# A change to a kernel

A Trainium2 kernel in Tile. Each change is traced through the code before it is run; then its result is given, and at the end why.

## The inputs

From the reference program:

~~~python
kernel_name = 'mk_seq_postln_d1_jaxref_r4_7253f3'
~~~

The reference program's inputs, by name, type and shape:

~~~text
L0_attn_x: float32 [8, 1024, 256]
L0_attn_Wq: float32 [256, 256]
L0_attn_bq: float32 [256]
L0_attn_Wk: float32 [256, 256]
L0_attn_bk: float32 [256]
L0_attn_Wv: float32 [256, 256]
L0_attn_bv: float32 [256]
L0_attn_Wo: float32 [256, 256]
L0_attn_bo: float32 [256]
L0_attn_ln_g: float32 [256]
L0_attn_ln_b: float32 [256]
L0_ffn_ln1_g: float32 [256]
L0_ffn_ln1_b: float32 [256]
L0_ffn_w1: float32 [1024, 256]
L0_ffn_b1: float32 [1024]
L0_ffn_ln2_g: float32 [1024]
L0_ffn_ln2_b: float32 [1024]
L0_ffn_w2: float32 [256, 1024]
L0_ffn_b2: float32 [256]
~~~

## The kernel

This version passes the check below.

~~~python
from contextlib import ExitStack
import concourse.bass as bass
import concourse.tile as tile
from concourse import mybir
from concourse.masks import make_identity
from concourse._compat import with_exitstack
F32 = mybir.dt.float32
I32 = mybir.dt.int32
F32R = mybir.dt.float32r
AF = mybir.ActivationFunctionType
ALU = mybir.AluOpType
AX = mybir.AxisListType
P = 128
EPS = 1e-5
XBUFS = 9
BANKS = {"tp": 1, "w": 3, "ph": 2, "pf": 2}
LAG = 6
RING = 10
ROUND = 12582912.0
@with_exitstack
def attn_ffn_postln_kernel(
    ctx: ExitStack,
    tc: tile.TileContext,
    x: bass.AP,
    wqkv: bass.AP,
    wo: bass.AP,
    w1: bass.AP,
    w2: bass.AP,
    rows: bass.AP,
    cols: bass.AP,
    out: bass.AP,
):
    nc = tc.nc
    B, N, C = x.shape
    HID = w1.shape[1]
    D = 16
    H = C // D
    KC = C // P
    HC = HID // P
    NT = N // P
    G = 4
    NB = NT // G
    TB = G * P
    const = ctx.enter_context(tc.tile_pool(name="const", bufs=1))
    xpool = ctx.enter_context(tc.tile_pool(name="xpool", bufs=XBUFS))
    small = ctx.enter_context(tc.tile_pool(name="small", bufs=4))
    big = ctx.enter_context(tc.tile_pool(name="big", bufs=1))
    ps = ctx.enter_context(tc.tile_pool(name="ps", bufs=2, space=bass.MemoryType.PSUM))
    wqkv_sb = const.tile([P, KC, 3 * C], F32, name="wqkv_sb")
    wo_sb = const.tile([P, KC, C], F32, name="wo_sb")
    t1 = const.tile([P, KC, HID], F32R, name="t1")
    t2 = const.tile([P, HC, C + 2], F32R, name="t2")
    rows_sb = const.tile([P, 3, C], F32, name="rows_sb")
    cols_sb = const.tile([P, cols.shape[1]], F32, name="cols_sb")
    blocks = [(b, g) for b in range(B) for g in range(NB)]
    xs = {}
    def of_block(dram, i):
        b, g = blocks[i]
        return dram[b].rearrange("(p t) c -> p t c", p=P)[:, g * G : (g + 1) * G, :]
    def load(i):
        if i < len(blocks):
            xs[i] = xpool.tile([P, G, C], F32, tag="x", name=f"x_{i}")
            nc.sync.dma_start(xs[i], of_block(x, i))
    w3 = wqkv.rearrange("(k p) o -> p k o", p=P)
    bkv = const.tile([P, 2 * KC], F32, name="bkv")
    b1 = const.tile([P, HC], F32, name="b1")
    load(0)
    nc.scalar.dma_start(wqkv_sb[:, :, C : 2 * C], w3[:, :, C : 2 * C])
    with nc.allow_non_contiguous_dma("vectors of 512 and 1024"):
        nc.gpsimd.dma_start(bkv, rows[C : 3 * C].rearrange("(i p) -> p i", p=P))
    nc.sync.dma_start(wqkv_sb[:, :, 0:C], w3[:, :, 0:C])
    nc.gpsimd.dma_start(rows_sb[:, 0, :], rows[0:C].partition_broadcast(P))
    load(1)
    nc.sync.dma_start(cols_sb, cols)
    nc.sync.dma_start(wo_sb, wo.rearrange("(k p) o -> p k o", p=P))
    nc.sync.dma_start(wqkv_sb[:, :, 2 * C :], w3[:, :, 2 * C :])
    load(2)
    nc.sync.dma_start(
        rows_sb[:, 1:3, :].rearrange("p a c -> p (a c)"),
        rows[3 * C : 5 * C].partition_broadcast(P),
    )
    with nc.allow_non_contiguous_dma("vectors of 512 and 1024"):
        nc.sync.dma_start(b1, rows[5 * C :].rearrange("(i p) -> p i", p=P))
    bq_b, bo_b, b2_b = rows_sb[:, 0, :], rows_sb[:, 1, :], rows_sb[:, 2, :]
    ln_g, ln_b = cols_sb[:, 0:2], cols_sb[:, 2:4]
    ln1_g, ln1_b = cols_sb[:, 4:6], cols_sb[:, 6:8]
    ln2_g, ln2_b = cols_sb[:, 8:16], cols_sb[:, 16:24]
    ident = const.tile([P, P], F32, name="ident")
    make_identity(nc, ident)
    ones = const.tile([P, P], F32, name="ones")
    nc.vector.memset(ones, 1.0)
    mhalf = const.tile([P, 2 * G], F32, name="mhalf")
    nc.vector.memset(mhalf, -0.5)
    pick = const.tile([2, 2, P], F32, name="pick")
    for i in range(2):
        nc.vector.tensor_scalar(pick[:, i, :], ones[:2, :], ident[:2, i : i + 1], None, ALU.mult)
    mask = const.tile([P, P], F32, name="mask")
    nc.gpsimd.memset(mask, 1.0)
    mask3 = mask.rearrange("p (h d) -> p h d", d=D)
    nc.gpsimd.affine_select(
        out=mask3, in_=mask3, compare_op=ALU.is_ge, fill=0.0, base=0,
        pattern=[[-D, P // D], [0, D]], channel_multiplier=1,
    )
    nc.gpsimd.affine_select(
        out=mask3, in_=mask3, compare_op=ALU.is_ge, fill=0.0, base=D - 1,
        pattern=[[D, P // D], [0, D]], channel_multiplier=-1,
    )
    def finish_all(steps):
        while True:
            try:
                next(steps)
            except StopIteration as end:
                return end.value
    def power(v, name):
        n = v.shape[1]
        y = small.tile([P, 2 * G], F32, tag="ny", name=f"ny_{name}")[:, :n]
        t = small.tile([P, 2 * G], F32, tag="nt", name=f"nt_{name}")[:, :n]
        nc.gpsimd.tensor_tensor(y, v, mhalf[:, :n], ALU.pow)
        yield LAG
        nc.vector.tensor_tensor(t, y, y, ALU.mult)
        yield
        nc.vector.scalar_tensor_tensor(t, t, -0.5, v, ALU.mult, ALU.mult)
        yield
        nc.vector.scalar_tensor_tensor(y, t, 1.5, y, ALU.add, ALU.mult)
        return y
    gs1 = const.tile([P, KC], F32, name="gs1")
    inv2 = const.tile([P, 1], F32, name="inv2")
    bh = const.tile([P, HC], F32, name="bh")
    shift = const.tile([P, 1], F32, name="shift")
    gm = const.tile([P, HC], F32, name="gm")
    g2sum = const.tile([P, C], F32, name="g2sum")
    bout = const.tile([P, C], F32, name="bout")
    w1s, w2s = (
        [big.tile([P, 2 * TB], F32, tag="u", bufs=RING, name=f"{name}_{i}") for i in range(2)]
        for name in ("w1", "w2")
    )
    for k in range(KC):
        nc.sync.dma_start(w1s[k], w1[k * P : (k + 1) * P, :])
    load(3)
    for k in range(2):
        nc.sync.dma_start(
            w2s[k].rearrange("p (j c) -> p j c", c=C),
            w2.rearrange("(j p) c -> p j c", p=P)[:, 4 * k : 4 * k + 4, :],
        )
    for i in range(4, XBUFS):
        load(i)
    def quantise(parts, t_sb, inv, name):
        part = small.tile([P, 2], F32, tag="part", name=f"part_{name}")
        for i, w in enumerate(parts):
            yield
            size = big.tile([P, 2 * TB], F32, tag="u", bufs=RING, name=f"size_{name}_{i}")
            nc.scalar.activation(size, w, AF.Abs, accum_out=part[:, i : i + 1])
        yield
        one = small.tile([P, 1], F32, tag="one", name=f"one_{name}")
        nc.vector.tensor_reduce(one, part, AX.X, ALU.add)
        yield
        total = ps.tile([P, TB], F32, tag="tp", bufs=1, name=f"total_{name}")
        nc.tensor.matmul(total[:, 0:1], ones, one, start=True, stop=True)
        mean = small.tile([P, 1], F32, tag="mean", name=f"mean_{name}")
        nc.vector.tensor_scalar(mean, total[:, 0:1], 1.0 / (C * HID), 1e-5, ALU.mult, ALU.max)
        scale = small.tile([P, 1], F32, tag="scale", name=f"scale_{name}")
        nc.vector.reciprocal(scale, mean)
        nc.vector.reciprocal(inv, scale)
        for i, w in enumerate(parts):
            yield
            nc.scalar.activation(w, w, AF.Copy, scale=scale)
            yield
            for c in range(0, 2 * TB, TB):
                piece = w[:, c : c + TB]
                nc.vector.tensor_scalar(piece, piece, 1.0, ROUND, ALU.min, ALU.add)
                nc.vector.tensor_scalar(t_sb(i, c), piece, -ROUND, -1.0, ALU.add, ALU.max)
                yield
    def rows_of(w, vecs, n, name):
        m = vecs(0).shape[1]
        pr = ps.tile([P, TB], F32, tag="tp", bufs=1, name=f"pr_{name}")
        for j in range(n):
            nc.tensor.matmul(pr[:m, :C], vecs(j), w(j), start=(j == 0), stop=(j == n - 1))
        row = big.tile([P, TB], F32, tag="u", bufs=RING, name=f"row_{name}")[:m, :C]
        nc.vector.tensor_copy(row, pr[:m, :C])
        yield
        pb = ps.tile([P, 2, C], F32, tag="tp", bufs=1, name=f"pb_{name}")
        for i in range(m):
            nc.tensor.matmul(
                pb[:, i, :], pick[:m, i, :], row, start=(i == 0), stop=(i == m - 1),
                skip_group_check=True,
            )
        return pb
    def prepare1():
        inv1 = const.tile([P, 1], F32, name="inv1")
        yield from quantise(w1s, lambda k, c: t1[:, k, c : c + TB], inv1, "w1")
        nc.vector.tensor_scalar(gs1, ln1_g, inv1, None, ALU.mult)
        yield
        pb = ps.tile([P, TB], F32, tag="tp", bufs=1, name="pb1")
        for j in range(HC):
            for k in range(KC):
                nc.tensor.matmul(
                    pb[:, j : j + 1], t1[:, k, j * P : (j + 1) * P].bitcast(F32),
                    ln1_b[:, k : k + 1], start=(j == 0 and k == 0),
                    stop=(j == HC - 1 and k == KC - 1), skip_group_check=True,
                )
        nc.vector.scalar_tensor_tensor(bh, pb[:, 0:HC], inv1, b1, ALU.mult, ALU.add)
    def prepare2():
        yield from quantise(w2s, lambda i, c: t2[:, 4 * i + c // C : 4 * i + c // C + 2, :C], inv2, "w2")
        yield
        gb = cols_sb[:, 8:24].rearrange("p (v j) -> p v j", v=2)
        pg = yield from rows_of(
            lambda j: t2[:, j, :C].bitcast(F32), lambda j: gb[:, :, j], HC, "2"
        )
        nc.vector.tensor_copy(g2sum, pg[:, 0, :])
        nc.vector.scalar_tensor_tensor(bout, pg[:, 1, :], inv2, b2_b, ALU.mult, ALU.add)
        yield
        power = const.tile([P, HC], F32, name="power")
        nc.vector.tensor_scalar(
            power.bitcast(I32), ln2_g.bitcast(I32), -0x800000, None, ALU.bitwise_and
        )
        nc.vector.tensor_scalar(
            gm.bitcast(I32), ln2_g.bitcast(I32), 0x7FFFFF, 0x3F800000,
            ALU.bitwise_and, ALU.bitwise_or,
        )
        inv = const.tile([P, HC], F32, name="inv_gm")
        nc.vector.reciprocal(inv, gm)
        nc.vector.tensor_copy(t2[:, :, C], inv)
        nc.vector.tensor_tensor(t2[:, :, C + 1], inv, t2[:, :, C].bitcast(F32), ALU.subtract)
        for j in range(HC):
            if j % 2 == 0:
                yield
            nc.vector.tensor_scalar(
                t2[:, j, :C], t2[:, j, :C].bitcast(F32), power[:, j : j + 1], None, ALU.mult
            )
    rs2_all = const.tile([P, B * NT], F32, name="rs2_all")
    wo_c = const.tile([P, KC, C], F32, name="wo_c")
    crow = const.tile([P, C], F32, name="crow")
    def prepare0():
        yield
        pc = yield from rows_of(
            lambda k: wo_sb[:, k, :], lambda k: ln_b[:, k : k + 1], KC, "0"
        )
        nc.vector.tensor_tensor(crow, pc[:, 0, :], bo_b, ALU.add)
        yield
        pm = ps.tile([P, TB], F32, tag="tp", bufs=1, name="ps_mean")
        for k in range(KC):
            nc.vector.tensor_scalar(
                wo_c[:, k, :], wo_sb[:, k, :], ln_g[:, k : k + 1], None, ALU.mult
            )
            nc.tensor.matmul(
                pm[:, 0:C], ones, wo_c[:, k, :], start=(k == 0), stop=(k == KC - 1)
            )
        for k in range(KC):
            nc.vector.scalar_tensor_tensor(
                wo_c[:, k, :], pm[:, 0:C], -1.0 / C, wo_c[:, k, :], ALU.mult, ALU.add
            )
    order = ctx.enter_context(tc.manual_schedule())
    xT, q, qT, ekT, ek, pa = {}, {}, {}, {}, {}, {}
    es, mb, z, mx, a0, aT, sT, sm = {}, {}, {}, {}, {}, {}, {}, {}
    ys, mvo = {}, {}
    def x_of(i):
        return xs[i]
    at = ["tp"]
    def bank(name):
        return ps.tile([P, TB], F32, tag=at[0], bufs=BANKS[at[0]], name=name)
    def turned(dst, src, k, name):
        pt = bank(name)
        for t in range(G):
            nc.tensor.transpose(pt[:, t * P : (t + 1) * P], src[:, t, k * P : (k + 1) * P], ident)
        nc.scalar.copy(dst, pt)
    def turn_x(i, k):
        if i >= len(blocks):
            return
        if k == 0:
            xT[i] = big.tile([P, KC, TB], F32, tag="xT", bufs=2, name=f"xT_{i}")
        turned(xT[i][:, k, :], x_of(i), k, f"ptx_{i}_{k}")
    def keys(i, c):
        b, g = blocks[i]
        if g == 0 and c == 0:
            mb[b] = small.tile([P, NB, KC], F32, tag="mb", name=f"mb_{b}")
            z[b] = small.tile([P, NB, KC], F32, tag="z", name=f"z_{b}")
        if c == 0:
            mx[i] = small.tile([P, KC], F32, tag="mx", name=f"mx_{i}")
            ekT[i] = []
        pk = ps.tile([P, TB], F32, tag="w", bufs=3, name=f"pk_{i}_{c}")
        for k in range(KC):
            nc.tensor.matmul(
                pk, wqkv_sb[:, k, C + c * P : C + (c + 1) * P], xT[i][:, k, :],
                start=(k == 0), stop=(k == KC - 1),
            )
        nc.vector.tensor_reduce(mx[i][:, c : c + 1], pk, AX.X, ALU.max)
        ekT[i].append(pk)
    def keys_bias(i):
        b, g = blocks[i]
        nb = small.tile([P, KC], F32, tag="nb", name=f"nb_{i}")
        nc.vector.tensor_tensor(mb[b][:, g, :], mx[i], bkv[:, 0:KC], ALU.add)
        more(1)
        nc.vector.tensor_tensor(nb, bkv[:, 0:KC], mb[b][:, g, :], ALU.subtract)
        mx[i] = nb
    def keys_exp(i):
        b, g = blocks[i]
        dst = big.tile([P, KC, TB], F32, tag="ekT", name=f"ekT_{i}")
        for c in range(KC):
            nc.scalar.activation(
                dst[:, c, :], ekT[i][c], AF.Exp, bias=mx[i][:, c : c + 1],
                accum_out=z[b][:, g, c : c + 1],
            )
        ekT[i] = dst
    def turn_keys(i, t):
        if t == 0:
            ek[i] = big.tile([P, G, C], F32, tag="ek", name=f"ek_{i}")
        pt = bank(f"pte_{i}_{t}")
        for n in range(2):
            for c in range(KC):
                nc.tensor.transpose(
                    pt[:, (n * KC + c) * P : (n * KC + c + 1) * P],
                    ekT[i][:, c, (t + n) * P : (t + n + 1) * P], ident,
                )
        nc.scalar.copy(ek[i][:, t : t + 2, :].rearrange("p t c -> p (t c)"), pt)
    def queries(i, t):
        if t == 0:
            q[i] = big.tile([P, G, C], F32, tag="q", bufs=2, name=f"q_{i}")
        pq = ps.tile([P, 2, C], F32, tag="w", bufs=3, name=f"pq_{i}_{t}")
        for n in range(2):
            for k in range(KC):
                nc.tensor.matmul(
                    pq[:, n, :], xT[i][:, k, (t + n) * P : (t + n + 1) * P],
                    wqkv_sb[:, k, 0:C], start=(k == 0), stop=(k == KC - 1),
                )
        nc.vector.tensor_tensor(
            q[i][:, t : t + 2, :], pq, bq_b.unsqueeze(1).to_broadcast([P, 2, C]), ALU.add
        )
    def heads(i):
        return q[i].rearrange("p t (h d) -> p (t h) d", d=D)
    def queries_max(i):
        qm = small.tile([P, G * H], F32, tag="qm", bufs=2, name=f"qm_{i}")
        nc.vector.tensor_reduce(qm, heads(i), AX.X, ALU.max)
        nc.gpsimd.tensor_tensor(
            heads(i), heads(i), qm.unsqueeze(2).to_broadcast([P, G * H, D]), ALU.subtract
        )
    def queries_exp(i):
        nc.scalar.activation(heads(i), heads(i), AF.Exp)
    def queries_sum(i):
        rq = small.tile([P, G * H], F32, tag="rq", bufs=2, name=f"rq_{i}")
        nc.vector.tensor_reduce(rq, heads(i), AX.X, ALU.add)
        more(1)
        nc.vector.reciprocal(rq, rq)
        nc.gpsimd.tensor_tensor(
            heads(i), heads(i), rq.unsqueeze(2).to_broadcast([P, G * H, D]), ALU.mult
        )
    def turn_queries(i, k):
        if not 0 <= i < len(blocks):
            return
        if k == 0:
            qT[i] = big.tile([P, KC, TB], F32, tag="qT", bufs=2, name=f"qT_{i}")
        turned(qT[i][:, k, :], q[i], k, f"ptq_{i}_{k}")
    def keys_x(i, c):
        if c == 0:
            pa[i] = ps.tile([P, KC, C], F32, tag="w", bufs=3, name=f"pa_{i}")
        for t in range(G):
            nc.tensor.matmul(
                pa[i][:, c, :], ek[i][:, t, c * P : (c + 1) * P], x_of(i)[:, t, :],
                start=(t == 0), stop=(t == G - 1),
            )
    def blocks_sum(b):
        m = small.tile([P, KC], F32, tag="m", name=f"m_{b}")
        nc.vector.tensor_tensor(m, mb[b][:, 0, :], mb[b][:, 1, :], ALU.max)
        e = small.tile([P, NB, KC], F32, tag="e", name=f"e_{b}")
        more(1)
        nc.vector.tensor_tensor(
            e, mb[b], m.unsqueeze(1).to_broadcast([P, NB, KC]), ALU.subtract
        )
        nc.scalar.activation(e, e, AF.Exp)
        es[b] = e, m
    def blocks_weights(b):
        e, m = es[b]
        nc.vector.tensor_tensor(z[b], z[b], e, ALU.mult)
        more(1)
        nc.vector.tensor_tensor(m, z[b][:, 0, :], z[b][:, 1, :], ALU.add)
        more(1)
        nc.vector.reciprocal(m, m)
        more(1)
        nc.vector.tensor_tensor(e, e, m.unsqueeze(1).to_broadcast([P, NB, KC]), ALU.mult)
    def first_block(b):
        e, _ = es[b]
        for c in range(KC):
            nc.scalar.activation(
                a0[b][:, c, :], a0[b][:, c, :], AF.Copy, scale=e[:, 0, c : c + 1]
            )
    def second_block(b):
        e, _ = es[b]
        for c in range(KC):
            nc.vector.scalar_tensor_tensor(
                a0[b][:, c, :], pa[2 * b + 1][:, c, :], e[:, 1, c : c + 1], a0[b][:, c, :],
                ALU.mult, ALU.add,
            )
    def state_turn(b):
        pt = bank(f"pta_{b}")
        for k in range(KC):
            for c in range(KC):
                nc.tensor.transpose(
                    pt[:, (k * KC + c) * P : (k * KC + c + 1) * P],
                    a0[b][:, c, k * P : (k + 1) * P], ident,
                )
        aT[b] = big.tile([P, KC, C], F32, tag="aT", name=f"aT_{b}")
        nc.scalar.copy(aT[b].rearrange("p k c -> p (k c)"), pt)
    def state_values(b):
        pst = bank(f"pst_{b}")
        sT[b] = big.tile([P, KC, P], F32, tag="sT", name=f"sT_{b}")
        for c in range(KC):
            for k in range(KC):
                nc.tensor.matmul(
                    pst[:, c * P : (c + 1) * P],
                    wqkv_sb[:, k, 2 * C + c * P : 2 * C + (c + 1) * P],
                    aT[b][:, k, c * P : (c + 1) * P], start=(k == 0), stop=(k == KC - 1),
                )
        for c in range(KC):
            nc.vector.scalar_tensor_tensor(
                sT[b][:, c, :], pst[:, c * P : (c + 1) * P], bkv[:, KC + c : KC + c + 1],
                mask, ALU.add, ALU.mult,
            )
    def state_out(b, c):
        if c == 0:
            sm[b] = big.tile([P, KC, P + C], F32, tag="sm", name=f"sm_{b}")
        pm = bank(f"psm_{b}_{c}")
        s0, m0 = (0, P) if c == 0 else (C, 0)
        nc.tensor.transpose(pm[:, s0 : s0 + P], sT[b][:, c, :], ident)
        nc.tensor.matmul(
            pm[:, m0 : m0 + C], sT[b][:, c, :], wo_c[:, c, :], start=True, stop=True
        )
        nc.scalar.copy(sm[b][:, c, :], pm[:, 0 : P + C])
    def attend(i, t):
        if not 0 <= i < len(blocks):
            return
        b, g = blocks[i]
        if t == 0:
            mvo[i] = small.tile([P, G, 2], F32, tag="mvo", name=f"mvo_{i}")
            ys[i] = big.tile([P, G, C], F32, tag="y", bufs=3, name=f"y_{i}")
        po = bank(f"po_{i}_{t}")
        for c in range(KC):
            nc.tensor.matmul(
                po[:, c * P : c * P + P + C], qT[i][:, c, t * P : (t + 1) * P],
                sm[b][:, c, :], start=(c == 0), stop=(c == KC - 1), skip_group_check=True,
            )
        o = big.tile([P, KC, P], F32, tag="o", bufs=4, name=f"o_{i}_{t}")
        nc.scalar.copy(o, po.rearrange("p (i c) -> p i c", c=P)[:, 0:4:3, :])
        nc.scalar.copy(ys[i][:, t, :], po[:, P : P + C])
        st = small.tile([P, 6], F32, tag="sto", name=f"sto_{i}_{t}")
        def rest():
            nc.vector.bn_stats(st, o.rearrange("p i c -> p (i c)"))
            yield
            nc.vector.bn_aggr(mvo[i][:, t, :], st)
        soon.append([rest(), 0])
    def norm(i):
        v = small.tile([P, 2 * NT], F32, tag="nv", name=f"nvo_{i}")[:, :G]
        nc.vector.tensor_scalar(v, mvo[i][:, :, 1], EPS, None, ALU.add)
        rs = yield from power(v, f"o_{i}")
        yield
        mv = small.tile([P, G, 2], F32, tag="mvy", name=f"mvy_{i}")
        for t in range(G):
            x_t = x_of(i)[:, t, :]
            nc.vector.scalar_tensor_tensor(
                x_t, ys[i][:, t, :], rs[:, t : t + 1], x_t, ALU.mult, ALU.add
            )
            yield
            st = small.tile([P, 6], F32, tag="st", name=f"st_y_{i}_{t}")
            nc.vector.bn_stats(st, x_t)
            yield
            nc.vector.bn_aggr(mv[:, t, :], st)
            yield
        v = small.tile([P, 2 * NT], F32, tag="nv", name=f"nvy_{i}")[:, : 2 * G]
        nc.vector.tensor_scalar(v[:, :G], mv[:, :, 1], EPS, None, ALU.add)
        yield
        nc.vector.tensor_scalar(v[:, G:], mv[:, :, 1], 1.0 + EPS, EPS * EPS, ALU.mult, ALU.add)
        rs = yield from power(v, f"y_{i}")
        yield
        sh = small.tile([P, G], F32, tag="shy", name=f"shy_{i}")
        nc.vector.scalar_tensor_tensor(sh, mv[:, :, 0], -1.0, rs[:, :G], ALU.mult, ALU.mult)
        rs2 = rs2_all[:, i * G : (i + 1) * G]
        yield
        nc.vector.tensor_tensor(rs2, rs[:, G:], rs[:, :G], ALU.mult)
        yield
        nc.vector.tensor_tensor(rs2, rs2, v[:, :G], ALU.mult)
        for t in range(G):
            applies.append((x_of(i)[:, t, :], sh[:, t : t + 1], rs[:, t : t + 1]))
    h0, hT, ph, u, sq, sqs, sums, sn, pf, mv, rs, sc, ms, zs = ({} for _ in range(14))
    def enter(i):
        h0[i] = big.tile([P, G, C], F32, tag="h0", name=f"h0_{i}")
        rs2 = rs2_all[:, i * G : (i + 1) * G]
        nc.gpsimd.tensor_tensor(
            h0[i], x_of(i), rs2.unsqueeze(2).to_broadcast([P, G, C]), ALU.mult
        )
        nc.gpsimd.dma_start(
            x_of(i), bout.unsqueeze(1).to_broadcast([P, G, C]), accum_op=ALU.add
        )
    def turn_input(i, k):
        if k == 0:
            tag = "xT" if i == len(blocks) - 2 else "hT"
            hT[i] = [
                big.tile([P, KC, TB], F32R, tag=tag, bufs=2, name=f"hT_{i}_{n}") for n in range(2)
            ]
        pt = bank(f"pth_{i}_{k}")
        for t in range(G):
            nc.tensor.transpose(
                pt[:, t * P : (t + 1) * P], h0[i][:, t, k * P : (k + 1) * P], ident
            )
        gain, (hi, lo) = gs1[:, k : k + 1], hT[i]
        nc.scalar.activation(hi[:, k, :], pt, AF.Copy, scale=gain)
        nc.vector.scalar_tensor_tensor(
            lo[:, k, :], pt, gain, hi[:, k, :].bitcast(F32), ALU.mult, ALU.subtract
        )
    held = small.tile([P, HC], F32, tag="held", bufs=1, name="held")
    def make_shift():
        one = small.tile([P, 1], F32, tag="one", name="one_shift")
        nc.scalar.activation(held, bh, AF.Gelu, accum_out=one)
        pk = ps.tile([P, TB], F32, tag="tp", bufs=1, name="pshift")
        nc.tensor.matmul(pk[:, 0:1], ones, one, start=True, stop=True)
        nc.vector.tensor_scalar(shift, pk[:, 0:1], -1.0 / HID, None, ALU.mult)
    def hidden(n):
        i, j = n // HC, n % HC
        ph[n] = ps.tile([P, TB], F32, tag="ph", bufs=2, name=f"ph_{n}")
        for s in range(2):
            for k in range(KC):
                nc.tensor.matmul(
                    ph[n], t1[:, k, j * P : (j + 1) * P], hT[i][s][:, k, :],
                    start=(s == 0 and k == 0), stop=(s == 1 and k == KC - 1),
                )
        nc.scalar.activation(ph[n], ph[n], AF.Gelu, bias=bh[:, j : j + 1])
        u[n] = big.tile([P, 2, TB], F32R, tag="u", bufs=RING, name=f"u_{n}")
        nc.scalar.activation(u[n][:, 0, :], ph[n], AF.Copy, scale=gm[:, j : j + 1])
        if n == 0:
            make_shift()
        if j == 0:
            sums[i] = big.tile([P, 2, TB], F32, tag="sums", bufs=2, name=f"sums_{i}")
        if j % 2 == 0:
            sq[i] = sums[i] if j == 0 else big.tile(
                [P, 2, TB], F32, tag="sq", bufs=2, name=f"sq_{n}"
            )
        sqs[n] = sq[i][:, j % 2, :]
        nc.scalar.activation(sqs[n], ph[n], AF.Square, bias=shift)
    def lower(n):
        i, j = n // HC, n % HC
        nc.vector.scalar_tensor_tensor(
            u[n][:, 1, :], ph[n], gm[:, j : j + 1], u[n][:, 0, :].bitcast(F32),
            ALU.mult, ALU.subtract,
        )
        if i < len(blocks) - 2:
            if j % 2 == 1 and j > 1:
                nc.gpsimd.dma_start(sums[i], sq[i], accum_op=ALU.add)
        elif j > 0:
            add_squares(n - 1)
            if j == HC - 1:
                add_squares(n)
    def add_squares(n):
        i, j = n // HC, n % HC
        if j > 0:
            nc.vector.tensor_tensor(sums[i][:, 0, :], sums[i][:, 0, :], sqs[n], ALU.add)
    def sum_halves(i):
        if i >= len(blocks) - 2:
            return
        nc.gpsimd.dma_start(sums[i][:, 0, :], sums[i][:, 1, :], accum_op=ALU.add)
    def sum_squares(i):
        pq = bank(f"psq_{i}").rearrange("p (t c) -> p t c", t=G)
        for t in range(G):
            nc.tensor.transpose(pq[:, t, :], sums[i][:, 0, t * P : (t + 1) * P], ident)
        sn[i] = small.tile([P, G], F32, tag="sn", name=f"sn_{i}")
        nc.vector.tensor_reduce(sn[i], pq, AX.X, ALU.add)
    def product(n, m):
        i, j = n // HC, n % HC
        if j == 0:
            tag = "w" if m == 1 and i > len(blocks) - 4 else "pf"
            pf[i, m] = [
                ps.tile([P, TB], F32, tag=tag, bufs=BANKS[tag], name=f"pf_{i}_{2 * m + t}")[:, : C + 2]
                for t in range(2)
            ]
        for t in range(2):
            for s in range(2):
                nc.tensor.matmul(
                    pf[i, m][t], u[n][:, s, (2 * m + t) * P : (2 * m + t + 1) * P], t2[:, j, :],
                    start=(j == 0 and s == 0), stop=(j == HC - 1 and s == 1),
                )
        if j == HC - 1:
            if m == 0:
                while behind:
                    more(1)
                zs[i] = big.tile([P, G, C + 2], F32, tag="z", name=f"z_{i}")
            for t in range(2):
                nc.scalar.copy(zs[i][:, 2 * m + t, :], pf[i, m][t])
            if i == len(blocks) - 1:
                (later if m else behind).append([rest(i, (2 * m, 2 * m + 2)), 0])
    def scales(i, tiles):
        lo, hi = tiles
        n = G if lo == 0 and i > 0 else 0
        v = small.tile([P, 2 * G], F32, tag="nv", name=f"nv_f_{i}_{lo}")[:, : n + hi - lo]
        if n:
            nc.vector.tensor_scalar(v[:, :n], mv[i - 1][:, :, 1], EPS, None, ALU.add)
            yield
        total = small.tile([P, G], F32, tag="total", name=f"total_{i}_{lo}")[:, : hi - lo]
        nc.vector.tensor_reduce(total, zs[i][:, lo:hi, C : C + 2], AX.X, ALU.add)
        yield
        dev = small.tile([P, G], F32, tag="dev", name=f"dev_{i}_{lo}")[:, : hi - lo]
        nc.vector.tensor_scalar(dev, total, 1.0 / HID, shift, ALU.mult, ALU.add)
        yield
        nc.vector.scalar_tensor_tensor(dev, dev, -1.0, dev, ALU.mult, ALU.mult)
        yield
        nc.vector.scalar_tensor_tensor(
            v[:, n:], sn[i][:, lo:hi], 1.0 / HID, dev, ALU.mult, ALU.add
        )
        yield
        nc.vector.tensor_scalar(v[:, n:], v[:, n:], EPS, EPS, ALU.add, ALU.max)
        r = yield from power(v, f"f_{i}_{lo}")
        if n:
            rs[i - 1] = r[:, :n]
        yield
        if lo == 0:
            sc[i] = small.tile([P, G], F32, tag="sc", name=f"sc_{i}")
            ms[i] = small.tile([P, G], F32, tag="ms", name=f"ms_{i}")
        nc.vector.tensor_scalar(sc[i][:, lo:hi], r[:, n:], inv2, None, ALU.mult)
        yield
        nc.vector.scalar_tensor_tensor(
            ms[i][:, lo:hi], total, -1.0 / HID, sc[i][:, lo:hi], ALU.mult, ALU.mult
        )
    def rest(i, tiles):
        lo, hi = tiles
        yield from scales(i, tiles)
        if lo == 0:
            if i > 0:
                finish(i - 1, rs[i - 1])
            mv[i] = small.tile([P, G, 2], F32, tag="mvf", name=f"mvf_{i}")
        for t in range(lo, hi):
            x_t = x_of(i)[:, t, :]
            yield
            nc.vector.scalar_tensor_tensor(
                x_t, zs[i][:, t, :C], sc[i][:, t : t + 1], x_t, ALU.mult, ALU.add
            )
            yield
            nc.vector.scalar_tensor_tensor(x_t, g2sum, ms[i][:, t : t + 1], x_t, ALU.mult, ALU.add)
        for t in range(lo, hi):
            st = small.tile([P, 6], F32, tag="st", name=f"st_f_{i}_{t}")
            yield
            nc.vector.bn_stats(st, x_of(i)[:, t, :])
            yield
            nc.vector.bn_aggr(mv[i][:, t, :], st)
        if i == len(blocks) - 1:
            yield
            v = small.tile([P, 2 * G], F32, tag="nv", name=f"nv_last_{lo}")[:, : hi - lo]
            nc.vector.tensor_scalar(v, mv[i][:, lo:hi, 1], EPS, None, ALU.add)
            r = yield from power(v, f"last_{lo}")
            sh = small.tile([P, G], F32, tag="sh", name=f"sh_{i}_{lo}")[:, : hi - lo]
            nc.vector.scalar_tensor_tensor(sh, mv[i][:, lo:hi, 0], -1.0, r, ALU.mult, ALU.mult)
            for t in range(lo, hi):
                x_t = x_of(i)[:, t, :]
                nc.scalar.activation(
                    x_t, x_t, AF.Identity, bias=sh[:, t - lo : t - lo + 1],
                    scale=r[:, t - lo : t - lo + 1],
                )
            nc.sync.dma_start(of_block(out, i)[:, lo:hi, :], x_of(i)[:, lo:hi, :])
    def finish(i, rs):
        sh = small.tile([P, G], F32, tag="sh", name=f"sh_{i}")
        nc.vector.scalar_tensor_tensor(sh, mv[i][:, :, 0], -1.0, rs, ALU.mult, ALU.mult)
        for t in range(G):
            x_t = x_of(i)[:, t, :]
            nc.gpsimd.tensor_scalar(
                x_t, x_t, rs[:, t : t + 1], sh[:, t : t + 1], ALU.mult, ALU.add
            )
        nc.sync.dma_start(of_block(out, i), x_of(i))
        load(i + XBUFS)
    def preparations():
        yield from prepare0()
        yield from prepare1()
        yield from prepare2()
    prep, applies = preparations(), []
    soon, behind, later = [], [], []
    low = []
    def more(n):
        for _ in range(n):
            done = False
            for queue in (soon, behind, later):
                while queue and not done:
                    steps, wait = queue[0]
                    if wait > 0:
                        break
                    wait = next(steps, soon)
                    if wait is soon:
                        queue.pop(0)
                        continue
                    queue[0][1] = wait or 0
                    done = True
                if done:
                    break
            passed()
    def passed():
        for queue in (soon, behind, later):
            if queue:
                queue[0][1] -= 1
    def apply(n):
        for _ in range(n):
            if applies:
                x_t, sh, rs = applies.pop(0)
                nc.scalar.activation(x_t, x_t, AF.Identity, bias=sh, scale=rs)
    ORDER = {
        "early": """
            q0 m q2 qm m k0 m st0 k1 kb m st1/w m p m st2 tq0 st3/w m p m ke bs tx0 m a/w m
            tq1/ph a/w p m tx1/ph a/w m te0 qe en m te2/ph m x0 m qs bw p a/w m ti0/tp m x1 cr m
            ti1/ph m
        """,
        "mid": """
            H q0 m H q2 qm m H A k0 m st0 sq/w H A k1 kb m H A st1/w m p H A m st2 H A tq0 st3/w
            m p H A m ke bs tx0 m a/w A m tq1/ph a/w p A m tx1/ph a/w m te0 qe en B m B te2/ph m
            B x0 m qs bw p B a/w m B ti0/tp B m x1 cr m B ti1/ph B m sh
        """,
        "16": """
            H m H m H A m st0 sq/w H A m H A st1/w m p H A m st2 H A tq0 st3/w m p H A m m a/w
            a/w A m tq1/ph a/w a/w p A m a/w a/w m en B m B m B m p B a/w a/w m B ti0/tp B m m B
            ti1/ph B m sh
        """,
        "17": """
            m4 H m4 H sq m4 H A B m4 H A B m4 H A B m4 H A B p en m4 H A B p m4 H A B p m4 A B m4
            A B sh ti0 m4 ti1 m4
        """,
        "18": """
            m4 H m4 H sq m4 H A B m4 H A B m4 H A B m4 H A B p en m4 H A B p m4 H A B p m4 A B m4
            A B sh ti0 m4 ti1 m4
        """,
        "19": """
            m4 H m4 H sq m4 H A B m4 H A B m4 H A B m4 H A B p en m4 H A B p m4 H A sh sq/w B p m4 A B m4 A B ti0 m4 ti1 m4
        """,
        "20": """
            m8 m8
        """,
    }
    count = dict.fromkeys(("H", "A", "B", "sh", "sq", "a", "tq", "en", "ti"), 0)
    def turn(what, n, parts=1):
        k = count[what]
        count[what] += k < n * parts
        return (k // parts, k % parts) if k < n * parts else None
    def piece(what, i):
        NBL, CHUNKS = len(blocks), len(blocks) * HC
        real = i < NBL
        b, g = i // NB, i % NB
        state = g == 0 and 0 < b <= B
        if what == "H":
            one = turn("H", CHUNKS)
            if one:
                assert count["ti"] >= (one[0] // HC + 1) * KC
                hidden(one[0])
                if low:
                    lower(low.pop())
                low.append(one[0])
        elif low:
            lower(low.pop())
        if what in ("A", "B"):
            one = turn(what, CHUNKS)
            if one:
                product(one[0], "AB".index(what))
        elif what[0] == "m":
            more(int(what[1:] or 4))
            next(prep, None)
        elif what == "p":
            apply(1)
        elif what in ("q0", "q2") and real:
            queries(i, int(what[1]))
        elif what == "qm" and real:
            queries_max(i)
        elif what == "qe" and real:
            queries_exp(i)
        elif what == "qs" and real:
            queries_sum(i)
        elif what in ("k0", "k1") and real:
            keys(i, int(what[1]))
        elif what == "kb" and real:
            keys_bias(i)
        elif what == "ke" and real:
            keys_exp(i)
        elif what == "bs" and real and g == 1:
            blocks_sum(b)
        elif what == "bw" and real and g == 1:
            blocks_weights(b)
        elif what in ("te0", "te2") and real:
            turn_keys(i, int(what[2]))
        elif what in ("x0", "x1") and real:
            keys_x(i, int(what[1]))
        elif what == "cr" and real:
            if g == 0:
                a0[b] = big.tile([P, KC, C], F32, tag="a0", bufs=2, name=f"a0_{b}")
                nc.scalar.copy(a0[b], pa[i])
            else:
                first_block(b)
                second_block(b)
            nc.gpsimd.dma_start(
                x_of(i), crow.unsqueeze(1).to_broadcast([P, G, C]), accum_op=ALU.add
            )
        elif what in ("tx0", "tx1"):
            turn_x(i + 1, int(what[2]))
        elif what[:2] == "tq" and i > 0:
            one = turn("tq", NBL, KC)
            if one:
                turn_queries(*one)
        elif what == "st0" and state:
            state_turn(b - 1)
        elif what == "st1" and state:
            state_values(b - 1)
        elif what in ("st2", "st3") and state:
            state_out(b - 1, int(what[2]) - 2)
        elif what == "a" and i > 1:
            one = turn("a", NBL, G)
            if one:
                assert count["tq"] >= (one[0] + 1) * KC
                attend(*one)
                if one[1] == G - 1:
                    later.append([norm(one[0]), 0])
        elif what == "en" and i > 2:
            one = turn("en", NBL)
            if one:
                while later and len(applies) < G:
                    more(1)
                apply(G)
                enter(one[0])
        elif what[:2] == "ti" and i > 2:
            one = turn("ti", NBL, KC)
            if one:
                n = one[0]
                assert count["en"] > n and count["H"] >= (n if n < NBL - 2 else n - 1) * HC
                turn_input(*one)
        elif what == "sh" and i > 3:
            one = turn("sh", NBL)
            if one:
                assert count["H"] - len(low) >= (one[0] + 1) * HC
                sum_halves(one[0])
        elif what == "sq" and i > 4:
            one = turn("sq", NBL)
            if one:
                n = one[0]
                assert count["sh"] > n
                sum_squares(n)
                if n < NBL - 1:
                    assert count["B"] >= (n + 1) * HC
                    behind.append([rest(n, (0, G)), 0])
    turn_x(0, 0)
    turn_x(0, 1)
    last = len(blocks)
    for i in range(last + 5):
        names = {last + k: str(16 + k) for k in range(5)}
        for what in ORDER[names.get(i, "early" if i < 4 else "mid")].split():
            what, _, tag = what.partition("/")
            at[0] = tag or "tp"
            piece(what, i)
        if i == 3:
            for _ in prep:
                pass
    assert all(n == len(blocks) * {"H": HC, "A": HC, "B": HC, "a": G, "tq": KC, "ti": KC}.get(w, 1)
               for w, n in count.items()), count
    while soon or behind or later:
        more(1)
_OUT_SHAPE = (8, 1024, 256)
def kernel(**inputs):
    import numpy as _np
    import concourse.bacc as _bacc
    import concourse.tile as _tile
    from concourse import mybir as _mybir
    from concourse.bass_utils import run_bass_kernel_spmd as _run
    a = {name: _np.asarray(v) for name, v in inputs.items()}
    at = {name[len("L0_attn_"):]: v for name, v in a.items() if name.startswith("L0_attn_")}
    ff = {name[len("L0_ffn_"):]: v for name, v in a.items() if name.startswith("L0_ffn_")}
    laid = {
        "x": at["x"],
        "wqkv": _np.concatenate([at["Wq"].T, at["Wk"].T, at["Wv"].T], axis=1),
        "wo": at["Wo"].T,
        "w1": ff["w1"].T,
        "w2": ff["w2"].T,
        "rows": _np.concatenate([at["bq"], at["bk"], at["bv"], at["bo"], ff["b2"], ff["b1"]]),
        "cols": _np.concatenate(
            [at["ln_g"], at["ln_b"], ff["ln1_g"], ff["ln1_b"], ff["ln2_g"], ff["ln2_b"]]
        ).reshape(-1, 128).T,
    }
    nc = _bacc.Bacc("TRN2", target_bir_lowering=False, num_devices=1)
    arrays, args = {}, []
    for name, v in laid.items():
        v = _np.ascontiguousarray(v)
        arrays[f"in_{name}_dram"] = v
        args.append(nc.dram_tensor(f"in_{name}_dram", v.shape, _mybir.dt.from_np(v.dtype), kind="ExternalInput").ap())
    args.append(nc.dram_tensor("out_0_dram", _OUT_SHAPE, _mybir.dt.float32, kind="ExternalOutput").ap())
    with _tile.TileContext(nc) as tc:
        attn_ffn_postln_kernel(tc, *args)
    r = _run(nc, [arrays], core_ids=[0])
    return r.results[0]["out_0_dram"]
~~~

## The check

Each version is built for the chip and then run in the instruction-level simulator with its race detector on. The run must end, and the outputs must be finite and agree with the reference within bounds. A version can fail by a data race, a semaphore race, a deadlock, NaN or inf, wrong values, a read of memory that it has not written, or a refusal by the build. The simulator fills memory that was never written with NaN and refuses most reads of bytes that still belong to an earlier tile. Tile gives a tile its slot at its first write; tiles of one tag take their slots in the order in which the code first writes them, while other ready work may be reordered; a deadlock over slots is found when the kernel is built.

## Change 1, to the kernel above

~~~diff
--- before.py
+++ after.py
@@ -13,7 +13,7 @@
 P = 128
 EPS = 1e-5
 XBUFS = 9
-BANKS = {"tp": 1, "w": 3, "ph": 2, "pf": 2}
+BANKS = {"tp": 1, "w": 1, "v": 2, "ph": 2, "pf": 2}
 LAG = 6
 RING = 10
 ROUND = 12582912.0
@@ -256,8 +256,11 @@
     def x_of(i):
         return xs[i]
     at = ["tp"]
+    applies, normed = [], set()
+    def bank_of(shape, name):
+        return ps.tile(shape, F32, tag=at[0], bufs=BANKS[at[0]], name=name)
     def bank(name):
-        return ps.tile([P, TB], F32, tag=at[0], bufs=BANKS[at[0]], name=name)
+        return bank_of([P, TB], name)
     def turned(dst, src, k, name):
         pt = bank(name)
         for t in range(G):
@@ -277,7 +280,7 @@
         if c == 0:
             mx[i] = small.tile([P, KC], F32, tag="mx", name=f"mx_{i}")
             ekT[i] = []
-        pk = ps.tile([P, TB], F32, tag="w", bufs=3, name=f"pk_{i}_{c}")
+        pk = bank_of([P, TB], f"pk_{i}_{c}")
         for k in range(KC):
             nc.tensor.matmul(
                 pk, wqkv_sb[:, k, C + c * P : C + (c + 1) * P], xT[i][:, k, :],
@@ -315,7 +318,7 @@
     def queries(i, t):
         if t == 0:
             q[i] = big.tile([P, G, C], F32, tag="q", bufs=2, name=f"q_{i}")
-        pq = ps.tile([P, 2, C], F32, tag="w", bufs=3, name=f"pq_{i}_{t}")
+        pq = bank_of([P, 2, C], f"pq_{i}_{t}")
         for n in range(2):
             for k in range(KC):
                 nc.tensor.matmul(
@@ -351,7 +354,7 @@
         turned(qT[i][:, k, :], q[i], k, f"ptq_{i}_{k}")
     def keys_x(i, c):
         if c == 0:
-            pa[i] = ps.tile([P, KC, C], F32, tag="w", bufs=3, name=f"pa_{i}")
+            pa[i] = bank_of([P, KC, C], f"pa_{i}")
         for t in range(G):
             nc.tensor.matmul(
                 pa[i][:, c, :], ek[i][:, t, c * P : (c + 1) * P], x_of(i)[:, t, :],
@@ -477,7 +480,8 @@
         yield
         nc.vector.tensor_tensor(rs2, rs2, v[:, :G], ALU.mult)
         for t in range(G):
-            applies.append((x_of(i)[:, t, :], sh[:, t : t + 1], rs[:, t : t + 1]))
+            applies.append((i, x_of(i)[:, t, :], sh[:, t : t + 1], rs[:, t : t + 1]))
+        normed.add(i)
     h0, hT, ph, u, sq, sqs, sums, sn, pf, mv, rs, sc, ms, zs = ({} for _ in range(14))
     def enter(i):
         h0[i] = big.tile([P, G, C], F32, tag="h0", name=f"h0_{i}")
@@ -513,7 +517,8 @@
         nc.vector.tensor_scalar(shift, pk[:, 0:1], -1.0 / HID, None, ALU.mult)
     def hidden(n):
         i, j = n // HC, n % HC
-        ph[n] = ps.tile([P, TB], F32, tag="ph", bufs=2, name=f"ph_{n}")
+        at[0] = "w" if i > len(blocks) - 4 and n % 3 == 2 else "ph"
+        ph[n] = bank(f"ph_{n}")
         for s in range(2):
             for k in range(KC):
                 nc.tensor.matmul(
@@ -539,7 +544,7 @@
             u[n][:, 1, :], ph[n], gm[:, j : j + 1], u[n][:, 0, :].bitcast(F32),
             ALU.mult, ALU.subtract,
         )
-        if i < len(blocks) - 2:
+        if i < len(blocks) - 1:
             if j % 2 == 1 and j > 1:
                 nc.gpsimd.dma_start(sums[i], sq[i], accum_op=ALU.add)
         elif j > 0:
@@ -549,9 +554,10 @@
     def add_squares(n):
         i, j = n // HC, n % HC
         if j > 0:
-            nc.vector.tensor_tensor(sums[i][:, 0, :], sums[i][:, 0, :], sqs[n], ALU.add)
+            engine = nc.gpsimd if j < HC - 2 else nc.vector
+            engine.tensor_tensor(sums[i][:, 0, :], sums[i][:, 0, :], sqs[n], ALU.add)
     def sum_halves(i):
-        if i >= len(blocks) - 2:
+        if i == len(blocks) - 1:
             return
         nc.gpsimd.dma_start(sums[i][:, 0, :], sums[i][:, 1, :], accum_op=ALU.add)
     def sum_squares(i):
@@ -563,11 +569,8 @@
     def product(n, m):
         i, j = n // HC, n % HC
         if j == 0:
-            tag = "w" if m == 1 and i > len(blocks) - 4 else "pf"
-            pf[i, m] = [
-                ps.tile([P, TB], F32, tag=tag, bufs=BANKS[tag], name=f"pf_{i}_{2 * m + t}")[:, : C + 2]
-                for t in range(2)
-            ]
+            at[0] = "v" if m == 1 and i > len(blocks) - 4 else "pf"
+            pf[i, m] = [bank(f"pf_{i}_{2 * m + t}")[:, : C + 2] for t in range(2)]
         for t in range(2):
             for s in range(2):
                 nc.tensor.matmul(
@@ -664,7 +667,7 @@
         yield from prepare0()
         yield from prepare1()
         yield from prepare2()
-    prep, applies = preparations(), []
+    prep = preparations()
     soon, behind, later = [], [], []
     low = []
     def more(n):
@@ -691,22 +694,22 @@
     def apply(n):
         for _ in range(n):
             if applies:
-                x_t, sh, rs = applies.pop(0)
+                _, x_t, sh, rs = applies.pop(0)
                 nc.scalar.activation(x_t, x_t, AF.Identity, bias=sh, scale=rs)
     ORDER = {
         "early": """
-            q0 m q2 qm m k0 m st0 k1 kb m st1/w m p m st2 tq0 st3/w m p m ke bs tx0 m a/w m
-            tq1/ph a/w p m tx1/ph a/w m te0 qe en m te2/ph m x0 m qs bw p a/w m ti0/tp m x1 cr m
+            q0/v m q2/w qm m k0/v m st0 k1/v kb m st1/v m p m st2 tq0 st3/v m p m ke bs tx0 m a/w m
+            tq1/ph a/v p m tx1/ph a/v m te0 qe en m te2/ph m x0/v m qs bw p a/w m ti0/tp m x1/v cr m
             ti1/ph m
         """,
         "mid": """
-            H q0 m H q2 qm m H A k0 m st0 sq/w H A k1 kb m H A st1/w m p H A m st2 H A tq0 st3/w
-            m p H A m ke bs tx0 m a/w A m tq1/ph a/w p A m tx1/ph a/w m te0 qe en B m B te2/ph m
-            B x0 m qs bw p B a/w m B ti0/tp B m x1 cr m B ti1/ph B m sh
+            H q0/v m H q2/w qm m H A k0/v m st0 sq/v H A k1/v kb m H A st1/v m p H A m st2 H A tq0 st3/w
+            m p H A m ke bs tx0 m a/v A m tq1/ph a/v p A m tx1/ph a/w m te0 qe en B m B te2/ph m
+            B x0/v m qs bw p B a/v m B ti0/tp B m x1/v cr m B ti1/ph B m sh
         """,
         "16": """
-            H m H m H A m st0 sq/w H A m H A st1/w m p H A m st2 H A tq0 st3/w m p H A m m a/w
-            a/w A m tq1/ph a/w a/w p A m a/w a/w m en B m B m B m p B a/w a/w m B ti0/tp B m m B
+            H m H m H A m st0 sq/v H A m H A st1/w m p H A m st2 H A tq0 st3/v m p H A m m a/v
+            a/w A m tq1/ph a/v a/v p A m a/w a/v m en B m B m B m p B a/v a/w m B ti0/tp B m m B
             ti1/ph B m sh
         """,
         "17": """
@@ -718,7 +721,7 @@
             A B sh ti0 m4 ti1 m4
         """,
         "19": """
-            m4 H m4 H sq m4 H A B m4 H A B m4 H A B m4 H A B p en m4 H A B p m4 H A sh sq/w B p m4 A B m4 A B ti0 m4 ti1 m4
+            m4 H m4 H sq m4 H A B m4 H A B m4 H A B m4 H A B p en m4 H A B p m4 H A sh sq/v B p m4 A B m4 A B ti0 m4 ti1 m4
         """,
         "20": """
             m8 m8
@@ -807,9 +810,10 @@
         elif what == "en" and i > 2:
             one = turn("en", NBL)
             if one:
-                while later and len(applies) < G:
+                while one[0] not in normed:
                     more(1)
-                apply(G)
+                while any(a[0] <= one[0] for a in applies):
+                    apply(1)
                 enter(one[0])
         elif what[:2] == "ti" and i > 2:
             one = turn("ti", NBL, KC)
~~~

### Trace

1. Hunks in order.
- `BANKS`: "w" goes from 3 to 1, and "v" appears with 2.
- `applies` moves up, beside a new `normed`; `bank_of` takes tag and bufs from `at[0]`.
- `keys`, `queries`, `keys_x`: PSUM tiles pk, pq, pa take the tag of the ORDER word.
- `norm`: tuples gain the block index, and `normed.add(i)` is new.
- `hidden`: tag "w" for blocks 13 to 15 when `n % 3 == 2`, otherwise "ph".
- `lower`, `add_squares`, `sum_halves`: block 14 moves to DMA accumulation; block 15 adds on gpsimd for j below 6.
- `product`: m = 1 in blocks 13 to 15 uses "v".
- `prep` and `apply`: adjusted to the new list.
- `ORDER`: words get "/v" or "/w".
- `en`: waits for `normed`, then drains the applies up to its block.

2. PSUM space. tp 1 + w 1 + v 2 + ph 2 + pf 2 = 8 banks. Each tile is [P, 512] F32 or [P, 2, 256] F32, so 2 KiB per partition, one bank. The Trainium skill's PSUM page gives 8 banks of 2 KiB per partition. Space closes at exactly 8.

3. Tag leakage. Could `at[0]` set inside `hidden` or `product` reach a later allocation? The main loop runs `at[0] = tag or "tp"` before every `piece`. `make_shift`, called inside `hidden`, names "tp" itself. `lower` and `more` allocate no PSUM through `at`. This closes.

4. New gpsimd adds. `engine.tensor_tensor(sums[i][:, 0, :], sums[i][:, 0, :], sqs[n], ALU.add)` has only SBUF operands (`sums`, `sq` from `big`), so the gpsimd ban on PSUM is not met. In block 15, j = 1 adds `sums[:, 1, :]`, j = 2 to 5 add on gpsimd, and 6 and 7 on vector. All are tracked tiles, so Tile orders the engine change.

5. Block 14 by DMA. At j = 3, 5, 7 `sq[i]` is accumulated into `sums[i]`, and j = 0, 1 fill `sums` itself. `sum_halves(14)` then adds half 1 to half 0. `sum_squares(14)` reads half 0 only. Every j is counted once. The DMA accumulations touch the same tile, so Tile orders them.

6. `en` loop. Can `while one[0] not in normed` spin for ever? At i = 3, block 0 had its four `attend` calls at i = 2, so `norm(0)` is in `later`, or has finished. `more(1)` decrements waits through `passed`, and `norm` ends with `normed.add(i)`. It terminates. The apply loop pops until no index ≤ n remains, which also ends.

7. "w" with one slot. In "mid", pq of `q2/w` is read by its own `tensor_tensor` inside `queries`, before the next w word. `st1/w` and `st3/w` are read inside `state_values` and `state_out`; `a/w` is copied out inside `attend`. In blocks 13 to 15, ph with n % 3 == 2 is last read in `lower`, which runs before the next such n, three chunks later. "w" closes.

8. "v" with two slots, "mid", i = 4 on. `q0/v` is released in place. `k0/v` takes one slot, `sq/v` the other and is released by its reduce, then `k1/v` takes it. Both pk tiles stay live until `keys_exp` (`ke`). Between `k1` and `ke` the words are `st1/w`, `st2` (tp), `tq0` (tp), `st3/w`: none is v. After `ke` come `a/v`, then `x0/v` holds pa with one `a/v` beside it. This fits.

9. "v" in "early". The line reads `k0/v m st0 k1/v kb m st1/v m p m st2 tq0 st3/v m p m ke`. At i = 0, 1 and 3, `state` is false: `g == 0 and 0 < b <= B` fails for b = 0, and for g = 1. At i = 2, b = 1 and g = 0, so `state` is true and st0 to st3 run for b - 1 = 0.
- `k0/v` writes pk_2_0 to the first v slot and `k1/v` writes pk_2_1 to the other.
- `keys` reduces each for the maximum, but keeps it: `ekT[i].append(pk)`. The last reader is `nc.scalar.activation(dst[:, c, :], ekT[i][c], AF.Exp, ...)` in `keys_exp`, at `ke`.
- `st1/v` allocates `pst_0` by `bank(f"pst_{b}")`, a third live v tile. Its first matmul must wait until pk_2_0 is released.

10. Is that wait a cycle, or only a delay? The scheduled part runs under `tc.manual_schedule()`, so each engine is taken to keep code order. On ScalarE, ahead of the `ke` Exp, stands `nc.scalar.copy(sm[b][:, c, :], pm[:, 0 : P + C])` of `st2`. That copy needs the `psm_0_0` transpose on TensorE, which reads `sT[0]`, which the vector `scalar_tensor_tensor` makes from `pst_0`. So: the pst_0 matmul waits for the Exp; the Exp stands behind the sm copy on ScalarE; the copy waits for pst_0. TensorE is also stopped at pst_0. The cycle is closed. Under the previous text the tag "w" had 3 slots, so pst_0 had a third one.

11. Could a reordering dissolve it? By data alone, the Exp needs only pk_2 and `nb` from `kb`, so a free scheduler could hoist it above the sm copy. The explicit ORDER words and `manual_schedule` speak against that freedom, though the body of that call is not printed. This leaves a small doubt.

12. "v" in "16" to "19". In "16" B belongs to block 12, so pf is tagged "pf"; `a/v`, `sq/v` and `st3/v` are each released within their word. In "17" and "18" sq is on "tp". In "19" the first `B` starts block 15 (120 products precede it), and pf_15_2 and pf_15_3 take both v slots until j = 7. After five B words comes `sh sq/v`: sq turns for 14 went to the first `sq`, so this is `sum_squares(15)`, taking a third v tile.

13. Its transposes on TensorE wait for pf_15_2, released by `nc.scalar.copy(zs[i][:, 2 * m + t, :], pf[i, m][t])` at j = 7, after B matmuls 5 to 7. These stand behind the transposes on TensorE. That is a second cycle, independent of the first, and again the old tag had a third slot.

14. Weighing. Space, operands, tag state, the accumulation change and the `en` loop close. Two slot cycles over "v" stand: first `st1/v` at i = 2, then `sq/v` at the last block. Both follow from code order and not from timing, and slot deadlocks are found when the kernel is built, before any value or race is judged. The forecast is a deadlock at build, met first at pst_0 waiting for pk_2_0; the doubt is whether the scheduling call allows hoisting.

Verdict before the run: it deadlocks (chance of passing: 8 in 100).

### Result

The version deadlocked.

~~~text
DeadlockException: Deadlock detected!
Tile pst_0_480 (needed by I-482, InstMatmult from kernel.py::410) is waiting for a slot of tag 'v' of pool 'ps' (bufs=2); all of that tag's slots are held by pk_2_0_462, pk_2_1_473.
If the tiles on a line above must be live at the same time, raise bufs= for their tag or give some of them another tag.
  line 882, in kernel: with _tile.TileContext(nc) as tc:
~~~

## Trying a fix

Step 9 found this: I-482's `pst_0_480` is `st1/v`, while `pk_2_0_462` and `pk_2_1_473` fill bufs=2. "early" `st3/v` repeats the slip before `ke`; steps 12 and 13 give `sq/v` in "19". All three words need the free "w" slot.

~~~diff
--- before.py
+++ after.py
@@ -699,5 +699,5 @@
     ORDER = {
         "early": """
-            q0/v m q2/w qm m k0/v m st0 k1/v kb m st1/v m p m st2 tq0 st3/v m p m ke bs tx0 m a/w m
+            q0/v m q2/w qm m k0/v m st0 k1/v kb m st1/w m p m st2 tq0 st3/w m p m ke bs tx0 m a/w m
             tq1/ph a/v p m tx1/ph a/v m te0 qe en m te2/ph m x0/v m qs bw p a/w m ti0/tp m x1/v cr m
             ti1/ph m
@@ -722,5 +722,5 @@
         """,
         "19": """
-            m4 H m4 H sq m4 H A B m4 H A B m4 H A B m4 H A B p en m4 H A B p m4 H A sh sq/v B p m4 A B m4 A B ti0 m4 ti1 m4
+            m4 H m4 H sq m4 H A B m4 H A B m4 H A B m4 H A B p en m4 H A B p m4 H A sh sq/w B p m4 A B m4 A B ti0 m4 ti1 m4
         """,
         "20": """
~~~

In "early", `pq` of `q2/w`, `pst_0` and `psm_0_1` follow one another in "w", each read before the next needs the slot. In "19", `ph_125` is the last hidden tile in "w" and `lower(125)` precedes `sq/w`. The banks still total 8. What remains is a fault hidden by the build failure, such as one in the changed accumulation of blocks 14 and 15; the counts found no other slot cycle. Chance of passing: 87 in 100.

The patched version deadlocked.

~~~text
DeadlockException: Deadlock detected!
Tile pst_1_937 (needed by I-939, InstMatmult from kernel.py::410) is waiting for a slot of tag 'v' of pool 'ps' (bufs=2); all of that tag's slots are held by pk_4_0_884, pk_4_1_910.
If the tiles on a line above must be live at the same time, raise bufs= for their tag or give some of them another tag.
  line 882, in kernel: with _tile.TileContext(nc) as tc:
~~~

### A second try, on top of the first

The first fault is gone: `pst_0` no longer appears. Its patch fell short, because the same slip stands in "mid". `pst_1_937` comes from `st1/v` at i = 4, where b = 2 and g = 0 make `state` true. `k0/v` and `k1/v` have filled both slots with `pk_4_0_884` and `pk_4_1_910`, which live until the Exp of `ke`. That Exp stands on ScalarE behind the `sm` copy of `st2`, which needs `pst_1`. Step 8 reads this word as `st1/w`, but the change wrote `st1/v`. A repair can keep every third tile out of "v" between `k1` and `ke`. The word `st1/w` does so: `pq_4_2` has been read in `queries`, and `st3/w` follows only after `state_values` has read `pst_1`. In "mid", `sq/v` comes before `k1/v` and may stay; "16" has no keys.

~~~diff
--- before.py
+++ after.py
@@ -704,5 +704,5 @@
         """,
         "mid": """
-            H q0/v m H q2/w qm m H A k0/v m st0 sq/v H A k1/v kb m H A st1/v m p H A m st2 H A tq0 st3/w
+            H q0/v m H q2/w qm m H A k0/v m st0 sq/v H A k1/v kb m H A st1/w m p H A m st2 H A tq0 st3/w
             m p H A m ke bs tx0 m a/v A m tq1/ph a/v p A m tx1/ph a/w m te0 qe en B m B te2/ph m
             B x0/v m qs bw p B a/v m B ti0/tp B m x1/v cr m B ti1/ph B m sh
~~~

With `st1/w`, nothing in "mid" asks for "v" between `k1/v` and `ke`, and "w" passes from `pq` to `pst` to `psm`, each read inside its own word. After `ke`, `pa` shares "v" with one `attend` tile at a time. Recounting "16" to "19" word by word finds no third lasting tile, and the bank total stays 8. The risk left lies in values or races of the changed accumulation. Chance of passing: 88 in 100.

The patched version passed the check.

The run confirms the cure for the check; nothing was run on a chip. It gives up four of the "v" placements: `st1` and `st3` in "early", `st1` in "mid" and the second `sq` in "19". In "early" and "mid", `pst` and the `psm` tile of `st3` now take turns in the single "w" slot. The `sq/w` and `st3/w` edits were not tested alone; by the count, `sq` in "19" could also go on "tp", as in "17", so the first try's "need the free "w" slot" is too strong for that word; no run shown tried it. The first forecast's "the counts found no other slot cycle" was false: `st1/v` stood in "mid".

## Why change 1 failed

The rule comes from the message: a tile gets no slot while earlier tiles of its tag hold them all. It becomes a deadlock when the release stands, in the code order that `manual_schedule` keeps on an engine, behind work that needs the waiting tile. Before the change, "w" had three slots, enough for two pk tiles kept until `ke` and one `pst` or `psm` beside them. The build stops on this, so no value was judged.

On a chip. The build stops while the instructions are being ordered, so no program exists and nothing reaches a chip.

The trace in hindsight. Steps 9 and 10 decided it and reached the reported cause.

Step 8 is false: "the words are `st1/w`, `st2` (tp), `tq0` (tp), `st3/w`: none is v". The failing "mid" has `st1/v`, and the second message reported exactly that place once "early" was mended. Step 14 is therefore false in "Two slot cycles over "v" stand": the "mid" one is a third place. Step 7 makes the same slip where it lists `st1/w` with the "w" words of "mid"; in the failing version `st1` is on "w" only in "16". Its conclusion that "w" closes does not depend on it, and the patched version passes with `st1/w` there.

Step 11 left open whether the scheduler hoists the Exp; both failing runs show that no reordering broke the cycle. Step 10 rested on the unprinted body of `manual_schedule`.

The fault of steps 12 and 13, `sq/v` in "19", was never reported: the failing build stopped first, and the first try had already moved it to "w". It stands on the count alone.

To carry over. When a PSUM tag is split into smaller ones, walk every order string separately, reading each word from the text, and count the tiles of each tag still awaiting their last reader, here the Exp at `ke`, when the next tile of that tag is first written. Where they fill the tag, ask whether each of those readers, or work that it waits for, stands behind work that needs the new tile; if one does not, the tile only waits.
